# A change to a kernel

A Trainium2 kernel in raw Bass. Each change is traced through the code before it is run; then its result is given, and at the end why.

## The inputs

From the reference program:

~~~python
kernel_name = 'mk_macaron_d1_jaxref_r8_d6a8ef'
~~~

The reference program's inputs, by name, type and shape:

~~~text
L0_attn_x: float32 [8, 512, 128]
L0_attn_w_qkv: float32 [128, 384]
L0_attn_w_out: float32 [128, 128]
L0_attn_b_out: float32 [128]
L0_attn_gamma: float32 [128]
L0_attn_beta: float32 [128]
L0_ffn_ln_gamma: float32 [128]
L0_ffn_ln_beta: float32 [128]
L0_ffn_fc1_q: int32 [128, 512]
L0_ffn_fc1_scales: float32 [1, 512]
L0_ffn_fc1_bias: float32 [512]
L0_ffn_fc2_q: int32 [512, 128]
L0_ffn_fc2_scales: float32 [4, 128]
L0_ffn_fc2_bias: float32 [128]
~~~

## The kernel

This version passes the check below. Parts that the changes do not touch are left out, as marked.

~~~python
from contextlib import ExitStack
import concourse.bass as bass
from concourse import mybir
F32 = mybir.dt.float32
F32R = mybir.dt.float32r
I32 = mybir.dt.int32
ACT = mybir.ActivationFunctionType
ALU = mybir.AluOpType
P = 128
B, S, D = 8, 512, 128
H, HD = 16, 8
F = 512
TT = S // P
FT = F // P
HG = 4
NG = H // HG
NP, PH = NG // 2, 2 * HG
STEPS = NG * TT
ROW = P // HG
SLOTS = ROW // HD
QK_SCALES = (HD ** -0.5, 1.0)
VW = P // HG
HW = VW // 2
QB = S // VW
LN_EPS = 1e-5
KERN_EPS = 1e-6
ZERO_POINT = 128.0
FIRST_FILLS = ["hT", "fc1.0", "fc1.1", "fc1.2", "fc1.3", "fc2", "uT", "v", "k", "q"]
PRE_FILLS = ["hT", "fc1.0", "fc1.1", "fc1.2", "fc1.3", "fc2", "uT", "k", "q", "v"]
BESIDE = ["load_x", "xr", "x1_beta", "u_bias"]
POST_FILLS = ["hT", "fc1.0", "fc1.1", "fc1.2", "fc1.3", "fc2"]
FIRST_PARTS = [("k0", 0), ("q0", 0), ("q0", 1), ("k0", 1)]
PE_FIRST = [
# ... lines 34 to 41 left out
PE_BEGIN = ["first.k.1", "first.q.1", "pre.hT@1"]
PE_ORDER = [
# ... lines 44 to 60 left out
BARE_STEPS = (3, 4, 5, 6, 7, 8, 10)
PE_LAST = ([], [
    "post.fc2.0@-2", "post.fc2.1@-2", "post.fc2.2@-2", "last.op.0@-1", "last.op.1@-1", "post.fc2.3@-2", "warm_up.23@-1",
    "last.hT.0@-1", "last.fc1.0.0@-1", "last.fc1.1.0@-1", "last.fc1.2.0@-1", "last.hT.1@-1", "last.fc1.3.0@-1",
    "last.low.0.0@-1", "last.low.1.0@-1", "last.low.2.0@-1", "last.low.3.0@-1", "last.fc1.0.1@-1", "last.fc1.1.1@-1",
    "last.low.0.1@-1", "last.fc1.2.1@-1", "last.low.1.1@-1", "last.fc1.3.1@-1", "last.low.2.1@-1", "last.low.3.1@-1",
    "last.fc2.0.0@-1", "last.fc2.0.1@-1", "last.fc2.1.0@-1", "last.fc2.2.0@-1", "last.fc2.1.1@-1", "last.fc2.3.0@-1",
    "last.fc2.2.1@-1", "last.fc2.3.1@-1"
])
ACT_FIRST = [
    "pre.load_x", "weights.w1_hi", "first.hT.0", "first.hT.1", "first.fc1.0.1", "first.fc1.1.1",
    "first.fc1.2.1", "first.fc1.3.1", "pre.load_x@1", "first.uT.0", "first.k0.0", "first.uT.1",
    "first.t_u.0", "first.q0.0", "first.q0.1", "first.k0.1", "first.t_u.1", "first.v.1"
]
ACT_BEGIN = ["first.k.1", "first.q.1", "pre.hT@1"]
ACT_ORDER = [
    ["pre.fc1.0@1"],
    ["pre.fc1.1@1"],
# ... lines 79 to 93 left out
ACT_LAST = [
    "last.hT.0@-1", "last.hT.1@-1", "last.fc1.0.1@-1", "post.store@-2", "last.fc1.1.1@-1", "last.fc1.2.1@-1",
    "last.fc1.3.1@-1", "last.store.0@-1", "last.store.1@-1"
]
DVE_FIRST = [
    "weights.slots", "first.x_stats.0", "first.x_stats.1", "weights.w1", "first.x_apply.0", "weights.w1_lo", "first.hT.0",
    "first.x_apply.1", "first.hT.1", "weights.b1", "weights.w2", "weights.w_qkv", "first.xr.1", "first.x1.0",
    "first.x1_stats.0", "first.x1.1", "first.x1_stats.1", "first.u_apply.0", "pre.x_stats@1", "first.uT.0",
    "first.u_apply.1", "first.k0.0", "first.uT.1", "first.q0.0", "first.q0.1", "first.k0.1"
]
DVE_BEGIN = ["first.k_lo.1", "first.q_lo.1", "pre.hT@1"]
DVE_ORDER = [
    ["oT.1@-1", "den.1@-1"],
    ["a.1@-1", "post.out@-2", "aT@-1"],
    ["post.y@-1", "post.y_stats@-1"],
# ... lines 109 to 122 left out
DVE_LAST = [
# ... lines 124 to 128 left out
POOL_FIRST = [
# ... lines 130 to 132 left out
POOL_ORDER = [
# ... lines 134 to 150 left out
POOL_LAST = [
    "last.y_stats.0@-1", "last.y_stats.1@-1", "last.x2_stats.0@-1", "last.x2_stats.1@-1", "last.mix@-1"
]
def heads_of(g):
    return slice(PH * (g // 2) + g % 2, PH * (g // 2 + 1), 2)
def tasks(b, names):
    for entry in names:
        name, _, offset = entry.partition("@")
        stage, _, what = name.partition(".")
        batch = b + int(offset or 0)
        if 0 <= batch < B and ((stage, batch) not in (("pre", 0), ("post", B - 1)) or what in BESIDE):
            yield stage, what, batch
def build(nc, x, w_qkv, w_out, fc1_q, fc2_q, fc2_scales, columns, lines, out):
    x_rows = x.rearrange("b (p t) d -> b p t d", t=TT)
    out_rows = out.rearrange("b (p t) d -> b p t d", t=TT)
    with ExitStack() as ctx:
        def sb(name, shape, dtype=F32):
            return ctx.enter_context(nc.sbuf_tensor(name, shape, dtype))
        def psum(name, shape):
            return ctx.enter_context(nc.psum_tensor(name, shape, F32))
        def sem(name):
            return ctx.enter_context(nc.semaphore(name))
        ident = sb("ident", [P, P])
        w_raw = sb("w_raw", [P, 3 * D])
        w1, w2 = sb("w1", [P, F]), sb("w2", [P, FT, D])
        w1_int, w2_int = sb("w1_int", [P, F], I32), sb("w2_int", [P, FT, D], I32)
        s2_rows = sb("s2_rows", [P, FT, D])
        w1_hi, w1_lo = sb("w1_hi", [P, F], F32R), sb("w1_lo", [P, F], F32R)
# ... lines 179 to 184 left out
        s1_col, b1_col = col_consts[:, 0:FT], col_consts[:, FT:2 * FT]
        g_col, be_col = col_consts[:, 2 * FT:2 * FT + 1], col_consts[:, 2 * FT + 1:2 * FT + 2]
        b2_rows, gamma_rows, beta_rows, bo_rows = (rows4[:, i, :] for i in range(4))
        b1_sum, b2_quarter = sb("b1_sum", [P, FT]), sb("b2_quarter", [P, D])
        minus_half = sb("minus_half", [P, 2, TT])
        class Stage:
            def __init__(self, n, fills):
                self.fills = fills
                self.x = sb(f"{n}_x", [P, TT, D])
                self.h = sb(f"{n}_h", [P, TT, D])
                self.xr = sb(f"{n}_xr", [P, TT, D])
                self.t_hi, self.t_lo = sb(f"{n}_t_hi", [P, S], F32R), sb(f"{n}_t_lo", [P, S], F32R)
                self.y = sb(f"{n}_y", [P, FT, S])
                self.bank = psum(f"{n}_bank", [P, S])
                self.full, self.free = sem(f"{n}_bank_full"), sem(f"{n}_bank_free")
                self.mixed = sem(f"{n}_mixed")
                self.t_hi_in = sem(f"{n}_t_hi_in")
                self.full_a, self.free_a = sem(f"{n}_full_first_half"), sem(f"{n}_free_first_half")
                self.t_hi_a = sem(f"{n}_t_hi_first_half")
                self.rows, self.rows_by_t, self.res = sem(f"{n}_rows"), sem(f"{n}_rows_by_t"), sem(f"{n}_residual")
            def n(self, fill):
                return self.fills.index(fill) + 1
            def n_at_edge(self, fill):
                return (FIRST_FILLS if self.fills is PRE_FILLS else self.fills).index(fill) + 1
        class Norm:
            def __init__(self, n, twice):
                self.twice = twice
                self.stats, self.mv = sb(f"{n}_stats", [P, TT, 6]), sb(f"{n}_mv", [P, TT, 2])
                self.var, self.rs = sb(f"{n}_var", [P, 2, TT]), sb(f"{n}_rs", [P, 2, TT])
                self.minus_mean, self.shift = sb(f"{n}_minus_mean", [P, TT]), sb(f"{n}_shift", [P, 2, TT])
                self.mix = sb(f"{n}_mix", [P, 2, TT])
                self.counted = sem(f"{n}_counted")
                self.measured = sem(f"{n}_measured")
                self.var_in, self.rs_in = sem(f"{n}_var_in"), sem(f"{n}_rs_in")
                self.shift_in, self.mix_in = sem(f"{n}_shift_in"), sem(f"{n}_mix_in")
                self.half_in, self.mean_in = sem(f"{n}_half_in"), sem(f"{n}_mean_in")
                self.counted_a, self.measured_a = sem(f"{n}_counted_first_half"), sem(f"{n}_measured_first_half")
                self.var_a, self.rs_a = sem(f"{n}_var_first_half"), sem(f"{n}_rs_first_half")
        pre, post = Stage("pre", PRE_FILLS), Stage("post", POST_FILLS)
        norm_x, norm_x1 = Norm("norm_x", True), Norm("norm_x1", False)
        norm_y, norm_x2 = Norm("norm_y", False), Norm("norm_x2", True)
        def cols_of(h):
            return slice(S // 2 * h, S // 2 * (h + 1))
        def tiles_of(h):
            return range(TT // 2 * h, TT // 2 * (h + 1))
        def rows_in(h):
            return slice(TT // 2 * h, TT // 2 * (h + 1))
        def half_bank(st, h):
            return ((pre, post) if st is pre else (post, pre))[h].bank
        def turn_bank(st, h):
            return half_bank(pre, h) if st is pre else (pre.bank, o_bank[0])[h]
        def of_half(first, whole, h, b):
            return (first, 1) if h == 0 else (whole, b + 1)
        def filled(st, h, fill):
            n = st.n_at_edge(fill)
            return (st.full_a, n) if h == 0 else (st.full, len(st.fills) * (0 if st is pre else B - 1) + n)
        def emptied(st, h, fill):
            if st is post and fill.startswith("fc1"):
                return last_silu, int(fill[-1]) + 1
            if st is post and h == 1:
                return last_free, ("hT", "fc2").index(fill) + 1
            if h == 1 or fill.startswith("fc1"):
                return st.free, len(st.fills) * (0 if st is pre else B - 1) + st.n_at_edge(fill)
            return st.free_a, st.n(fill) - sum(f.startswith("fc1") for f in st.fills[:st.n(fill)])
        def free_before(st, b, fill):
            return len(st.fills) * b + st.n(fill) - 1
        def first_bank(i, h):
            return scores[1][:, h, cols_of(h)] if i == 0 else (scores[0][:, 0, :], o_bank[0])[h][:, cols_of(h)]
        def first_high(i):
            return (post.t_hi, post.t_lo)[i]
        def copied(g, b):
            return 64 * (b + 1 if g > 0 else b)
        t_u = sb("t_u", [P, S])
        u1, x1 = sb("u1", [P, TT, D]), sb("x1", [P, TT, D])
        x1_beta, u1_bias = sb("x1_beta", [P, 2, TT, D]), sb("u1_bias", [P, 2, TT, D])
# ... lines 260 to 268 left out
        y_rows = sb("y_rows", [P, TT, D])
# ... lines 270 to 275 left out
        wqkv_loaded, wo_loaded = sem("wqkv_loaded"), sem("wo_loaded")
        cols_loaded, rows_loaded = sem("cols_loaded"), sem("rows_loaded")
        b1_added, b1_link, b1_ready, b2_ready = sem("b1_added"), sem("b1_link"), sem("b1_ready"), sem("b2_ready")
        w_link, w2_link, wqk_link = sem("w_link"), sem("w2_link"), sem("wqk_link")
        w1_ready, w2_ready, wqkv_ready = sem("w1_ready"), sem("w2_ready"), sem("wqkv_ready")
        ident_ready, ident_zero, warm_ready, v_ready = sem("ident_ready"), sem("ident_zero"), sem("warm_ready"), sem("v_ready")
        x_loaded = sem("x_loaded")
        high_in = [sem("q_high_in"), sem("k_high_in")]
        qk_in = [sem(f"qk_in{g}") for g in range(NG)]
        slots_link, slots_ready, w_first_ready = sem("slots_link"), sem("slots_ready"), sem("w_first_ready")
        first_made, first_high_in, first_in = sem("first_made"), sem("first_high_in"), sem("first_in")
        v_in = sem("v_in")
        u_rows, u_rows_by_t, u_hi_in, u_lo_in = (sem("u_rows"), sem("u_rows_by_t"), sem("u_hi_in"),
                                                  sem("u_lo_in"))
        last_silu, last_free = sem("last_silu"), sem("last_bank_free_second_half")
        u_hi_a, u_lo_a, x_loaded_a = sem("u_hi_first_half"), sem("u_lo_first_half"), sem("x_loaded_first_half")
# ... lines 292 to 303 left out
        def rows_to(op, g, first):
            return op[first::2, g, :].bitcast(F32)
        def rows_of(i, parts, g):
            return qk_parts[i][ROW * g:ROW * (g + 1), parts, :].bitcast(F32)
        @block.sync
        def _(sp):
            sp.dma_start(pre.x[:, rows_in(1), :], x_rows[0][:, rows_in(1), :]).then_inc(x_loaded, 16)
            for dst, src, loaded in (
                (w1_int[:, :], fc1_q, w1_loaded),
                (w2_int[:, :, :], fc2_q.rearrange("(g p) n -> p g n", p=P), w2_loaded),
                (s2_rows[:, :, :], fc2_scales.unsqueeze(0).to_broadcast([P, FT, D]), w2_loaded),
                (w_raw[:, :], w_qkv, wqkv_loaded),
            ):
                sp.dma_start(dst, src).then_inc(loaded, 16)
            for j in range(HG):
                for pair in range(NP):
                    to, of = VW * j + 2 * HD * pair, HD * (PH * pair + 2 * j)
                    sp.dma_start(wo[to:to + 2 * HD, :], w_out[of:of + 2 * HD, :]).then_inc(wo_loaded, 16)
            def iteration(b):
                n, per = b + 1, len(PRE_FILLS)
                for g in range(NG):
                    if n > 0:
                        sp.wait_ge(scores_done[1], 2 * STEPS * b + 2 * TT * (g + 1))
                    if n == 0 and g == 0:
                        continue
                    if n == 0 and g == 1:
                        sp.wait_ge(*emptied(pre, 1, "k"))
                    elif g == 0:
                        sp.wait_ge(pre.free, per * n + pre.n("k"))
                    for i in range(2):
                        sp.dma_start(rows_to(k_op, g, i), rows_of(1, slice(0, 2), g)).then_inc(qk_in[g], 16)
                    if n == 0 and g == 1:
                        sp.wait_ge(*emptied(pre, 1, "q"))
                    elif g == 0:
                        sp.wait_ge(pre.free, per * n + pre.n("q"))
                    for i in range(2):
                        sp.dma_start(rows_to(q_op, g, i), rows_of(0, i, g).unsqueeze(1).to_broadcast([ROW, 2, S])
                                     ).then_inc(qk_in[g], 16)
            for b in range(-1, B - 1):
                iteration(b)
# ... lines 344 to 346 left out
            def next_fill(st, b, fill):
                if free_before(st, b, fill) > 0:
                    pe.wait_ge(st.free, free_before(st, b, fill))
            def warm_up(n):
                for _ in range(n):
                    mm(o_bank[1][:, 0:P], ident[:, :], ident[:, :], start=True, stop=True)
            def keep_warm(n):
                pe.wait_ge(pre.free, len(PRE_FILLS) * B)
                for _ in range(n):
                    mm(pre.bank[:, 0:P], ident[:, :], ident[:, :], start=True, stop=True)
            def transposes(st, b, rows, done):
                pe.wait_ge(done, b + 1)
                for t in range(TT):
                    last = transpose(st.bank[:, P * t:P * (t + 1)], rows[:, t, :], ident[:, :])
                last.then_inc(st.full, 1)
            def by_tokens(into, tokens, t, w, start, stop):
                for j in range(HG):
                    part = slice(P * t + VW * j, P * t + VW * (j + 1))
                    last = mm(into[VW * j:VW * (j + 1), P * t:P * (t + 1)], tokens[:, part], w, start=start, stop=stop)
                return last
            def two_products(into, w_hi, w_lo, t_hi):
                mm(into, w_hi, t_hi, start=True, stop=False)
                mm(into, w_lo, t_hi, start=False, stop=False)
            def ffn(st, b, what):
                if what == "hT":
                    next_fill(st, b, "hT")
                    if st is post:
                        pe.wait_ge(y_done, b + 1)
                    transposes(st, b, st.h, st.rows)
                elif what.startswith("fc1"):
                    f = int(what[-1])
                    cols, into = slice(P * f, P * (f + 1)), st.bank[:, :]
                    next_fill(st, b, what)
                    two_products(into, w1_hi[:, cols], w1_lo[:, cols], st.t_hi[:, :])
                    mm(into, w1_hi[:, cols], st.t_lo[:, :], start=False, stop=True).then_inc(st.full, 1)
                elif what.startswith("fc2"):
                    f = int(what[-1])
                    if f == 0:
                        next_fill(st, b, "fc2")
                    pe.wait_ge(st.free, len(st.fills) * b + st.n(f"fc1.{f}"))
                    for t in range(TT):
                        last = by_tokens(st.bank, st.y[:, f, :], t, w2[:, f, :], f == 0 and t == 0, f == FT - 1 and t == TT - 1)
                    if f == FT - 1:
                        last.then_inc(st.full, 1)
# ... lines 391 to 528 left out
            def bias_of_beta():
                pe.wait_ge(cols_loaded, 16)
                pe.wait_ge(w_link, 1)
                for f in range(FT):
                    last = mm(o_bank[0][:, f:f + 1], w1[:, P * f:P * (f + 1)], be_col, start=True, stop=True)
                last.then_inc(b1_added, 1)
            def work(b, names):
                for stage, what, tb in tasks(b, names):
                    if stage == "warm_up":
                        warm_up(int(what))
                    elif what == "b1":
                        bias_of_beta()
                    elif stage in ("first", "last"):
                        edge(pre if stage == "first" else post, tb, what[:-2], int(what[-1]))
                    else:
                        task(stage, what, tb)
# ... lines 545 to 560 left out
            work(B, early)
            step_values(B - 1, STEPS - 1)
            work(B, late)
        @block.scalar
        def _(act):
            activation = nc.scalar.activation
            act.dma_start(pre.x[:, rows_in(0), :], x_rows[0][:, rows_in(0), :]).then_inc(x_loaded_a, 16)
            act.dma_start(col_consts[:, :], columns.rearrange("(p n) -> p n", p=P)).then_inc(cols_loaded, 16)
            act.dma_start(rows4[:, :, :], lines.unsqueeze(0).to_broadcast([P, 4, D])).then_inc(rows_loaded, 16)
            def ffn(st, b, what):
                per = len(st.fills)
                if what == "hT":
                    act.wait_ge(st.full, per * b + st.n("hT"))
                    activation(st.t_hi[:, :], st.bank[:, :], ACT.Copy).then_inc(st.t_hi_in, 1)
                elif what.startswith("fc1"):
                    f = int(what[-1])
                    act.wait_ge(st.full, per * b + st.n(what))
                    activation(st.y[:, f, :], st.bank[:, :], ACT.Silu, bias=b1_sum[:, f:f + 1],
                               scale=s1_col[:, f:f + 1]).then_inc(st.free, 1)
            def task(stage, what, b):
                if stage == "pre":
                    per = len(PRE_FILLS)
                    if what == "uT":
                        act.wait_ge(pre.full, per * b + pre.n("uT"))
                        activation(pre.t_hi[:, :], pre.bank[:, :], ACT.Copy).then_inc(u_hi_in, 1)
                        activation(t_u[:, :], pre.bank[:, :], ACT.Copy).then_inc(pre.free, 1)
# ... lines 587 to 594 left out
                    elif what == "v":
                        if b > 0:
                            act.wait_ge(v_in, NG * b)
                        act.wait_ge(pre.full, per * b + pre.n("v"))
                        activation(v_rows[:, :, :], pre.bank[:, :].rearrange("p (t d) -> p t d", t=TT), ACT.Copy
                                   ).then_inc(pre.free, 1)
                    elif what == "load_x" and b > 0:
                        act.wait_ge(pre.rows, b)
                        act.wait_ge(pre.mixed, b)
                        act.dma_start(pre.x[:, :, :], x_rows[b]).then_inc(x_loaded, 16)
                    elif what in pre.fills:
                        ffn(pre, b, what)
                elif stage == "post":
                    if what == "y_apply":
                        act.wait_ge(norm_y.shift_in, b + 1)
                        for t in range(TT):
                            last = activation(y_rows[:, t, :], y_rows[:, t, :], ACT.Identity,
                                              bias=norm_y.shift[:, 0, t:t + 1], scale=norm_y.rs[:, 0, t:t + 1])
                        last.then_inc(yn_in, 1)
                    elif what == "store":
                        act.wait_ge(post.free, len(POST_FILLS) * b + post.n("fc2"))
                        act.dma_start(out_rows[b], o_rows[:, :, :]).then_inc(out_stored, 16)
                    elif what in post.fills:
# ... lines 618 to 653 left out
            def prepare_w1_hi():
                act.wait_ge(w_link, 1)
                act.wait_ge(cols_loaded, 16)
                activation(w1_hi[:, :], w1[:, :], ACT.Copy, scale=g_col).then_inc(w_link, 1)
            def work(b, names):
                for stage, what, tb in tasks(b, names):
                    if stage == "weights":
                        prepare_w1_hi()
                    elif stage in ("first", "last"):
                        edge(pre if stage == "first" else post, tb, what[:-2], int(what[-1]))
                    else:
                        task(stage, what, tb)
# ... lines 666 to 681 left out
        def _(dve):
            v = nc.vector
            def prepare_slots():
                dve.wait_ge(ident_ready, 1)
                by_slot = ident[:, :].rearrange("p (r c) -> p r c", c=SLOTS)
                v.tensor_reduce(low_slot[:, 0:1], by_slot[:, :, 1::2], mybir.AxisListType.XY, ALU.add)
                v.tensor_reduce(low_slot[:, 1:2], by_slot[:, :, 2:4], mybir.AxisListType.XY, ALU.add).then_inc(slots_link, 1)
                dve.wait_ge(slots_link, 1)
                for i in range(2):
                    v.tensor_scalar(sign_slot[:, i:i + 1], low_slot[:, i:i + 1], 2.0 * QK_SCALES[i], -QK_SCALES[i],
                                    ALU.mult, ALU.add).then_inc(slots_ready, 1)
                dve.wait_ge(slots_ready, 2)
                v.tensor_scalar(low_slot[:, 0:1], low_slot[:, 0:1], QK_SCALES[0], None, ALU.mult
                                ).then_inc(slots_ready, 1)
            def prepare_w1():
                dve.wait_ge(w1_loaded, 16)
                v.tensor_scalar(w1[:, :], w1_int[:, :], -ZERO_POINT, None, ALU.add).then_inc(w_link, 1)
            def prepare_w1_lo():
                dve.wait_ge(w_link, 2)
                v.scalar_tensor_tensor(w1_lo[:, :], w1[:, :], g_col, w1_hi[:, :].bitcast(F32),
                                       ALU.mult, ALU.subtract).then_inc(w1_ready, 1)
            def prepare_b1():
                dve.wait_ge(b1_added, 1)
                dve.wait_ge(cols_loaded, 16)
                v.tensor_tensor(b1_sum[:, :], o_bank[0][:, 0:FT], s1_col, ALU.mult).then_inc(b1_link, 1)
                dve.wait_ge(b1_link, 1)
                v.tensor_tensor(b1_sum[:, :], b1_sum[:, :], b1_col, ALU.add).then_inc(b1_ready, 1)
            def prepare_w2():
                dve.wait_ge(w2_loaded, 32)
                v.tensor_scalar(w2[:, :, :], w2_int[:, :, :], 0.25, -0.25 * ZERO_POINT, ALU.mult, ALU.add).then_inc(w2_link, 1)
                dve.wait_ge(w2_link, 1)
                v.tensor_tensor(w2[:, :, :], w2[:, :, :], s2_rows[:, :, :], ALU.mult).then_inc(w2_ready, 1)
# ... lines 714 to 728 left out
            def row_stats(norm, b, rows):
                for t in range(TT):
                    last = v.bn_stats(norm.stats[:, t, :], rows[:, t, :])
                last.then_inc(norm.counted, 1)
                dve.wait_ge(norm.counted, b + 1)
                if b > 0:
                    dve.wait_ge(norm.shift_in, b)
                    if norm.twice:
                        dve.wait_ge(norm.mix_in, 2 * b)
                for t in range(TT):
                    last = v.bn_aggr(norm.mv[:, t, :], norm.stats[:, t, :])
                last.then_inc(norm.measured, 1)
            def low_t(st, hi_in, count, done):
                dve.wait_ge(hi_in, count)
                v.tensor_tensor(st.t_lo[:, :], st.bank[:, :], st.t_hi[:, :].bitcast(F32), ALU.subtract
                                ).then_inc(done, 1)
            def task(stage, what, b):
# ... lines 746 to 763 left out
                    if b > 0:
                        dve.wait_ge(op_done, b)
                    v.transpose(aT[:, :], a_t[:, :, :, :, :].rearrange("p c a o d -> p (c a o d)")).then_inc(aT_in, 1)
                elif stage == "pre":
                    per = len(PRE_FILLS)
                    if what == "x_stats":
                        dve.wait_ge(x_loaded, 16 * (b + 1))
                        row_stats(norm_x, b, pre.x)
                    elif what == "hT":
                        low_t(pre, pre.t_hi_in, b + 1, pre.free)
                    elif what == "x1":
                        dve.wait_ge(pre.full, per * b + pre.n("fc2"))
                        dve.wait_ge(pre.res, b + 1)
                        if b > 0:
                            dve.wait_ge(x1_beta_in, b)
                            dve.wait_ge(u_rows, b)
                        v.tensor_tensor(x1[:, :, :], pre.bank[:, :].rearrange("p (t d) -> p t d", t=TT),
                                        pre.xr[:, :, :], ALU.add).then_inc(pre.free, 1)
                    elif what == "x1_stats":
                        dve.wait_ge(pre.free, per * b + pre.n("fc2"))
# ... lines 784 to 790 left out
                elif stage == "post":
# ... lines 792 to 800 left out
                    elif what == "x2":
                        dve.wait_ge(yg_in, b + 1)
                        dve.wait_ge(x1_beta_in, b + 1)
                        if b > 0:
                            dve.wait_ge(post.rows, b)
                            dve.wait_ge(post.res, b)
                        v.tensor_tensor(post.x[:, :, :], y_rows[:, :, :], x1_beta[:, b % 2, :, :], ALU.add
                                        ).then_inc(x2_done, 1)
                    elif what == "x2_stats":
                        dve.wait_ge(x2_done, b + 1)
                        row_stats(norm_x2, b, post.x)
                    elif what == "hT":
                        low_t(post, post.t_hi_in, b + 1, post.free)
                    elif what == "out":
                        dve.wait_ge(post.full, per * b + post.n("fc2"))
                        dve.wait_ge(post.res, b + 1)
                        if b > 0:
                            dve.wait_ge(out_stored, 16 * b)
                        v.tensor_tensor(o_rows[:, :, :], post.bank[:, :].rearrange("p (t d) -> p t d", t=TT),
                                        post.xr[:, :, :], ALU.add).then_inc(post.free, 1)
            def half_stats(norm, b, rows, h):
                for t in tiles_of(h):
                    last = v.bn_stats(norm.stats[:, t, :], rows[:, t, :])
                last.then_inc(norm.counted if h else norm.counted_a, 1)
                dve.wait_ge(*of_half(norm.counted_a, norm.counted, h, b))
                if b > 0:
                    dve.wait_ge(norm.shift_in, b)
                    if norm.twice:
                        dve.wait_ge(norm.mix_in, 2 * b)
                for t in tiles_of(h):
                    last = v.bn_aggr(norm.mv[:, t, :], norm.stats[:, t, :])
                last.then_inc(norm.measured if h else norm.measured_a, 1)
            def normalise(norm, b, dst, rows, i, done, by_t, h):
                dve.wait_ge(*of_half(norm.measured_a, norm.measured, h, b))
                dve.wait_ge(*of_half(norm.rs_a, norm.rs_in, h, b))
                for t in tiles_of(h):
                    v.tensor_scalar(dst[:, t, :], rows[:, t, :], norm.mv[:, t, 0:1], norm.rs[:, i, t:t + 1],
                                    ALU.subtract, ALU.mult).then_inc(by_t if t < TT - 1 else done, 1)
            def edge(st, b, what, h):
                cols, into, ts = cols_of(h), half_bank(st, h), rows_in(h)
                done = st.free_a if h == 0 else st.free if st is pre else last_free
                if what == "x_stats":
                    dve.wait_ge(*((x_loaded, 16) if h else (x_loaded_a, 16)))
                    half_stats(norm_x, b, pre.x, h)
                elif what == "x_apply" and st is pre:
                    normalise(norm_x, b, pre.h, pre.x, 1, pre.rows, pre.rows_by_t, h)
                elif what == "xr" and st is pre:
                    dve.wait_ge(pre.mixed, 1)
                    dve.wait_ge(rows_loaded, 16)
                    v.scalar_tensor_tensor(pre.xr[:, :, :], b2_rows.unsqueeze(1).to_broadcast([P, TT, D]), 0.25, pre.xr[:, :, :],
                                           ALU.mult, ALU.add).then_inc(pre.res, 1)
                elif what == "xr":
                    dve.wait_ge(norm_x2.mix_in, 2 * (b + 1))
                    dve.wait_ge(*of_half(x2_a, x2_done, h, b))
                    dve.wait_ge(b2_ready, 1)
                    dve.wait_ge(post.free, len(POST_FILLS) * b)
                    for t in tiles_of(h):
                        last = v.scalar_tensor_tensor(post.xr[:, t, :], post.x[:, t, :], norm_x2.mix[:, 0, t:t + 1],
                                                      b2_quarter[:, :], ALU.mult, ALU.add)
                    last.then_inc(post.mixed, 1)
                    dve.wait_ge(post.mixed, b + 1 + h)
                    for t in tiles_of(h):
                        last = v.tensor_scalar(post.xr[:, t, :], post.xr[:, t, :], norm_x2.mix[:, 1, t:t + 1], None, ALU.add)
                    last.then_inc(post.res, 1)
# ... lines 865 to 901 left out
                elif what == "y_apply":
                    dve.wait_ge(*of_half(norm_y.measured_a, norm_y.measured, h, b))
                    dve.wait_ge(rows_loaded, 16)
                    for t in tiles_of(h):
# ... lines 906 to 908 left out
                elif what == "x2":
                    dve.wait_ge(*((y_link, 1) if h else (y_link_a, 1)))
                    dve.wait_ge(*of_half(norm_y.rs_a, norm_y.rs_in, h, b))
                    dve.wait_ge(x1_beta_in, b + 1)
                    dve.wait_ge(post.rows, b)
                    dve.wait_ge(post.res, b)
                    for t in tiles_of(h):
                        last = v.scalar_tensor_tensor(post.x[:, t, :], y_rows[:, t, :], norm_y.rs[:, 0, t:t + 1],
                                                      x1_beta[:, b % 2, t, :], ALU.mult, ALU.add)
                    last.then_inc(x2_done if h else x2_a, 1)
                elif what == "x2_stats":
                    dve.wait_ge(*of_half(x2_a, x2_done, h, b))
                    half_stats(norm_x2, b, post.x, h)
                elif what == "x_apply":
                    normalise(norm_x2, b, post.h, post.x, 1, post.rows, post.rows_by_t, h)
                elif what == "out":
                    dve.wait_ge(*filled(post, h, "fc2"))
                    dve.wait_ge(post.res, b + 1 + h)
                    dve.wait_ge(out_stored, 16 * b)
                    v.tensor_tensor(o_rows[:, ts, :], into[:, cols].rearrange("p (t d) -> p t d", d=D), post.xr[:, ts, :],
                                    ALU.add).then_inc(done, 1)
            def work(b, names):
                prepare = {"slots": prepare_slots, "w1": prepare_w1, "w1_lo": prepare_w1_lo, "b1": prepare_b1, "w2": prepare_w2,
                           "w_qkv": prepare_qkv}
                for stage, what, tb in tasks(b, names):
                    if stage == "weights":
                        prepare[what]()
                    elif stage in ("first", "last"):
                        edge(pre if stage == "first" else post, tb, what[:-2], int(what[-1]))
                    else:
                        task(stage, what, tb)
# ... lines 940 to 953 left out
        def _(pool):
# ... lines 955 to 965 left out
            def prepare_b2():
                pool.wait_ge(rows_loaded, 16)
                p.tensor_scalar(b2_quarter[:, :], b2_rows, 0.25, 0.0, ALU.mult, ALU.add).then_inc(b2_ready, 1)
            def prepare_first():
                pool.wait_ge(wqkv_ready, 1)
                for to, of in ((first_hi, wqk_hi), (first_lo, wqk_lo)):
                    last = p.tensor_copy(to[:, :, :].rearrange("p i (r c) -> p i r c", c=SLOTS),
                                         of[:, :, 0:ROW].bitcast(F32).unsqueeze(3).to_broadcast([P, 2, ROW, SLOTS]))
                last.then_inc(w_first_ready, 1)
# ... lines 975 to 1003 left out
            def normalise(norm, b, dst, rows, i):
                pool.wait_ge(norm.shift_in, b + 1)
                for t in range(TT):
                    last = p.tensor_scalar(dst[:, t, :], rows[:, t, :], norm.rs[:, i, t:t + 1],
                                           norm.shift[:, i, t:t + 1], ALU.mult, ALU.add)
                return last
            def mix(norm, b):
                pool.wait_ge(norm.mean_in, b + 1)
                p.tensor_scalar(norm.var[:, 0, :], norm.mv[:, :, 1], 1.0, LN_EPS, ALU.mult, ALU.add).then_inc(norm.half_in, 1)
                pool.wait_ge(norm.half_in, 3 * b + 1)
                p.tensor_tensor(norm.rs[:, 0, :], norm.var[:, 0, :], minus_half[:, 0, :], ALU.pow).then_inc(norm.half_in, 1)
                pool.wait_ge(norm.half_in, 3 * b + 2)
                p.tensor_tensor(norm.shift[:, 0, :], norm.minus_mean[:, :], norm.rs[:, 0, :], ALU.mult
                                ).then_inc(norm.half_in, 1)
                p.tensor_scalar(norm.mix[:, 0, :], norm.rs[:, 0, :], 0.5, 1.0, ALU.mult, ALU.add).then_inc(norm.mix_in, 1)
                pool.wait_ge(norm.half_in, 3 * (b + 1))
                p.tensor_scalar(norm.mix[:, 1, :], norm.shift[:, 0, :], 0.5, 0.0, ALU.mult, ALU.add).then_inc(norm.mix_in, 1)
            def residual(norm, st, b):
                mix(norm, b)
                pool.wait_ge(norm.mix_in, 2 * (b + 1))
                if b > 0:
                    pool.wait_ge(st.free, len(st.fills) * (b - 1) + st.n("fc2"))
                for t in range(TT):
                    last = p.tensor_scalar(st.xr[:, t, :], st.x[:, t, :], norm.mix[:, 0, t:t + 1],
                                           norm.mix[:, 1, t:t + 1], ALU.mult, ALU.add)
                last.then_inc(st.mixed, 1)
                if st is pre and b == 0:
                    return
                if st is pre and b == 1:
                    prepare_b2()
                pool.wait_ge(st.mixed, b + 1)
                pool.wait_ge(b2_ready, 1)
                p.tensor_tensor(st.xr[:, :, :], st.xr[:, :, :], b2_quarter[:, :].unsqueeze(1).to_broadcast([P, TT, D]),
                                ALU.add).then_inc(st.res, 1)
            def task(stage, what, b):
                if stage == "v_in":
# ... lines 1040 to 1044 left out
                    else:
                        pool.wait_ge(pre.free, len(PRE_FILLS) * b + pre.n("v"))
                    if b > 0:
                        pool.wait_ge(pv_done, STEPS * (b - 1) + TT * (g + 1))
                    heads, first = heads_of(g), HW * (g % 2)
                    rows = v_rows[:, :, :].rearrange("p t (h d) -> p t h d", d=HD)[:, :, heads, :]
                    by_one = v_op[:, :, heads, first + HD:first + HD + 1].to_broadcast([P, TT, HG, HD])
                    p.tensor_tensor(v_op[:, :, heads, first:first + HD], rows, by_one, ALU.mult).then_inc(v_in, 1)
                elif stage == "pre":
                    if what == "x_stats":
                        deviations(norm_x, b)
                    elif what == "x_apply":
                        if b > 0:
                            pool.wait_ge(pre.full, len(PRE_FILLS) * (b - 1) + pre.n("hT"))
                        normalise(norm_x, b, pre.h, pre.x, 1).then_inc(pre.rows, 1)
                    elif what == "xr":
                        residual(norm_x, pre, b)
                    elif what == "uT":
                        pool.wait_ge(pre.free, len(PRE_FILLS) * b + pre.n("uT"))
                        p.tensor_tensor(pre.t_lo[:, :], t_u[:, :], pre.t_hi[:, :].bitcast(F32), ALU.subtract
                                        ).then_inc(u_lo_in, 1)
                    elif what == "x1_stats":
                        deviations(norm_x1, b)
                    elif what == "u_apply":
                        if b > 0:
                            pool.wait_ge(pre.full, len(PRE_FILLS) * (b - 1) + pre.n("uT"))
                            pool.wait_ge(u_bias_in, b)
                        normalise(norm_x1, b, u1, x1, 0).then_inc(u_rows, 1)
                    elif what == "x1_beta":
                        if b == 0:
                            pool.wait_ge(rows_loaded, 16)
                        pool.wait_ge(pre.free, len(PRE_FILLS) * b + pre.n("fc2"))
                        if b > 1:
                            pool.wait_ge(x2_done, b - 1)
# ... lines 1079 to 1081 left out
                elif stage == "post":
# ... lines 1083 to 1099 left out
                                        ).then_inc(yg_in, 1)
                    elif what == "x2_stats":
                        deviations(norm_x2, b)
                    elif what == "x_apply":
                        if b > 0:
                            pool.wait_ge(post.full, len(POST_FILLS) * (b - 1) + post.n("hT"))
                        normalise(norm_x2, b, post.h, post.x, 1).then_inc(post.rows, 1)
                    elif what == "xr":
                        residual(norm_x2, post, b)
            def work(b, names):
                for stage, what, tb in tasks(b, names):
                    if stage == "weights":
                        prepare_first()
                    elif (stage, what) == ("last", "mix"):
                        mix(norm_x2, tb)
                    elif stage in ("first", "last"):
                        norm = {"x_stats": norm_x, "x1_stats": norm_x1, "y_stats": norm_y, "x2_stats": norm_x2}[what[:-2]]
                        half_deviations(norm, tb, int(what[-1]))
                    else:
                        task(stage, what, tb)
# ... lines 1120 to 1124 left out
_INS = ['L0_attn_x', 'L0_attn_w_qkv', 'L0_attn_w_out', 'L0_ffn_fc1_q', 'L0_ffn_fc2_q', 'L0_ffn_fc2_scales']
_COLUMNS = ['L0_ffn_fc1_scales', 'L0_ffn_fc1_bias', 'L0_ffn_ln_gamma', 'L0_ffn_ln_beta']
_LINES = ['L0_ffn_fc2_bias', 'L0_attn_gamma', 'L0_attn_beta', 'L0_attn_b_out']
def kernel(**inputs):
# ... lines 1129 to 1134 left out
    def given(name, a):
        arrays[f"in_{name}_dram"] = a
        args.append(nc.dram_tensor(f"in_{name}_dram", a.shape, _mybir.dt.from_np(a.dtype), kind="ExternalInput").ap())
# ... lines 1138 to 1142 left out
    out = nc.dram_tensor("out_0_dram", (B, S, D), F32, kind="ExternalOutput").ap()
# ... lines 1144 to 1147 left out
~~~

## The check

Each version is built for the chip and then run in the instruction-level simulator with its race detector on. The run must end, and the outputs must be finite and agree with the reference within bounds. A version can fail by a data race, a semaphore race, a deadlock, NaN or inf, wrong values, a read of memory that it has not written, or a refusal by the build. The simulator fills memory that was never written with NaN and refuses most reads of bytes that still belong to an earlier tile. The race detector takes semaphore waits and drains, with what follows from them, as order. Queue order serves between TensorE's matmuls and transposes, except in the row-tile case below; on another engine it does not order a compute instruction's write after an earlier compute instruction's read, whatever the distance. It also counts as data races, when nothing orders them, two engines on one PSUM bank and 32-partition quadrant, reads included; two matmuls from different row tiles of one tiling mode into one bank and quadrant; and two Pool instructions in which different Q7 cores both read or both write the same 16 partitions, the cores being counted from each operand's start partition. A wait on an engine's compute instruction covers its earlier compute instructions. Most reads of SBUF or PSUM bytes last written under another tensor's name are refused, padding included.

## Change 1, to the kernel above

~~~diff
--- before.py
+++ after.py
@@ -68,8 +68,8 @@
     "last.fc2.2.1@-1", "last.fc2.3.1@-1"
 ])
 ACT_FIRST = [
-    "pre.load_x", "weights.w1_hi", "first.hT.0", "first.hT.1", "first.fc1.0.1", "first.fc1.1.1",
-    "first.fc1.2.1", "first.fc1.3.1", "pre.load_x@1", "first.uT.0", "first.k0.0", "first.uT.1",
+    "weights.w1_hi", "first.hT.0", "first.hT.1", "first.fc1.0.1", "first.fc1.1.1",
+    "first.fc1.2.1", "first.fc1.3.1", "first.uT.0", "first.k0.0", "first.uT.1",
     "first.t_u.0", "first.q0.0", "first.q0.1", "first.k0.1", "first.t_u.1", "first.v.1"
 ]
 ACT_BEGIN = ["first.k.1", "first.q.1", "pre.hT@1"]
@@ -97,9 +97,9 @@
 ]
 DVE_FIRST = [
     "weights.slots", "first.x_stats.0", "first.x_stats.1", "weights.w1", "first.x_apply.0", "weights.w1_lo", "first.hT.0",
-    "first.x_apply.1", "first.hT.1", "weights.b1", "weights.w2", "weights.w_qkv", "first.xr.1", "first.x1.0",
-    "first.x1_stats.0", "first.x1.1", "first.x1_stats.1", "first.u_apply.0", "pre.x_stats@1", "first.uT.0",
-    "first.u_apply.1", "first.k0.0", "first.uT.1", "first.q0.0", "first.q0.1", "first.k0.1"
+    "first.x_apply.1", "first.hT.1", "weights.b1", "weights.w2", "weights.w_qkv", "pre.x_stats@1", "first.xr.1", "first.x1.0",
+    "first.x1_stats.0", "first.x1.1", "first.x1_stats.1", "first.u_apply.0", "first.u_apply.1", "first.uT.0",
+    "first.k0.0", "first.uT.1", "first.q0.0", "first.q0.1", "first.k0.1"
 ]
 DVE_BEGIN = ["first.k_lo.1", "first.q_lo.1", "pre.hT@1"]
 DVE_ORDER = [
@@ -188,9 +188,9 @@
         b1_sum, b2_quarter = sb("b1_sum", [P, FT]), sb("b2_quarter", [P, D])
         minus_half = sb("minus_half", [P, 2, TT])
         class Stage:
-            def __init__(self, n, fills):
+            def __init__(self, n, fills, buffers):
                 self.fills = fills
-                self.x = sb(f"{n}_x", [P, TT, D])
+                self.two_x = [sb(f"{n}_x{i}", [P, TT, D]) for i in range(buffers)]
                 self.h = sb(f"{n}_h", [P, TT, D])
                 self.xr = sb(f"{n}_xr", [P, TT, D])
                 self.t_hi, self.t_lo = sb(f"{n}_t_hi", [P, S], F32R), sb(f"{n}_t_lo", [P, S], F32R)
@@ -202,6 +202,8 @@
                 self.full_a, self.free_a = sem(f"{n}_full_first_half"), sem(f"{n}_free_first_half")
                 self.t_hi_a = sem(f"{n}_t_hi_first_half")
                 self.rows, self.rows_by_t, self.res = sem(f"{n}_rows"), sem(f"{n}_rows_by_t"), sem(f"{n}_residual")
+            def x(self, b):
+                return self.two_x[b % len(self.two_x)]
             def n(self, fill):
                 return self.fills.index(fill) + 1
             def n_at_edge(self, fill):
@@ -220,7 +222,7 @@
                 self.half_in, self.mean_in = sem(f"{n}_half_in"), sem(f"{n}_mean_in")
                 self.counted_a, self.measured_a = sem(f"{n}_counted_first_half"), sem(f"{n}_measured_first_half")
                 self.var_a, self.rs_a = sem(f"{n}_var_first_half"), sem(f"{n}_rs_first_half")
-        pre, post = Stage("pre", PRE_FILLS), Stage("post", POST_FILLS)
+        pre, post = Stage("pre", PRE_FILLS, 2), Stage("post", POST_FILLS, 1)
         norm_x, norm_x1 = Norm("norm_x", True), Norm("norm_x1", False)
         norm_y, norm_x2 = Norm("norm_y", False), Norm("norm_x2", True)
         def cols_of(h):
@@ -279,7 +281,7 @@
         w_link, w2_link, wqk_link = sem("w_link"), sem("w2_link"), sem("wqk_link")
         w1_ready, w2_ready, wqkv_ready = sem("w1_ready"), sem("w2_ready"), sem("wqkv_ready")
         ident_ready, ident_zero, warm_ready, v_ready = sem("ident_ready"), sem("ident_zero"), sem("warm_ready"), sem("v_ready")
-        x_loaded = sem("x_loaded")
+        x_loaded = [sem(f"x_loaded{i}") for i in range(2)]
         high_in = [sem("q_high_in"), sem("k_high_in")]
         qk_in = [sem(f"qk_in{g}") for g in range(NG)]
         slots_link, slots_ready, w_first_ready = sem("slots_link"), sem("slots_ready"), sem("w_first_ready")
@@ -307,7 +309,7 @@
             return qk_parts[i][ROW * g:ROW * (g + 1), parts, :].bitcast(F32)
         @block.sync
         def _(sp):
-            sp.dma_start(pre.x[:, rows_in(1), :], x_rows[0][:, rows_in(1), :]).then_inc(x_loaded, 16)
+            sp.dma_start(pre.x(0)[:, rows_in(1), :], x_rows[0][:, rows_in(1), :]).then_inc(x_loaded[0], 16)
             for dst, src, loaded in (
                 (w1_int[:, :], fc1_q, w1_loaded),
                 (w2_int[:, :, :], fc2_q.rearrange("(g p) n -> p g n", p=P), w2_loaded),
@@ -315,6 +317,7 @@
                 (w_raw[:, :], w_qkv, wqkv_loaded),
             ):
                 sp.dma_start(dst, src).then_inc(loaded, 16)
+            sp.dma_start(pre.x(1)[:, :, :], x_rows[1]).then_inc(x_loaded[1], 16)
             for j in range(HG):
                 for pair in range(NP):
                     to, of = VW * j + 2 * HD * pair, HD * (PH * pair + 2 * j)
@@ -564,7 +567,7 @@
         @block.scalar
         def _(act):
             activation = nc.scalar.activation
-            act.dma_start(pre.x[:, rows_in(0), :], x_rows[0][:, rows_in(0), :]).then_inc(x_loaded_a, 16)
+            act.dma_start(pre.x(0)[:, rows_in(0), :], x_rows[0][:, rows_in(0), :]).then_inc(x_loaded_a, 16)
             act.dma_start(col_consts[:, :], columns.rearrange("(p n) -> p n", p=P)).then_inc(cols_loaded, 16)
             act.dma_start(rows4[:, :, :], lines.unsqueeze(0).to_broadcast([P, 4, D])).then_inc(rows_loaded, 16)
             def ffn(st, b, what):
@@ -598,10 +601,11 @@
                         act.wait_ge(pre.full, per * b + pre.n("v"))
                         activation(v_rows[:, :, :], pre.bank[:, :].rearrange("p (t d) -> p t d", t=TT), ACT.Copy
                                    ).then_inc(pre.free, 1)
-                    elif what == "load_x" and b > 0:
-                        act.wait_ge(pre.rows, b)
-                        act.wait_ge(pre.mixed, b)
-                        act.dma_start(pre.x[:, :, :], x_rows[b]).then_inc(x_loaded, 16)
+                    elif what == "load_x" and b > 1:
+                        if b > 1:
+                            act.wait_ge(pre.rows, b - 1)
+                            act.wait_ge(pre.mixed, b - 1)
+                        act.dma_start(pre.x(b)[:, :, :], x_rows[b]).then_inc(x_loaded[b % 2], 16)
                     elif what in pre.fills:
                         ffn(pre, b, what)
                 elif stage == "post":
@@ -767,8 +771,8 @@
                 elif stage == "pre":
                     per = len(PRE_FILLS)
                     if what == "x_stats":
-                        dve.wait_ge(x_loaded, 16 * (b + 1))
-                        row_stats(norm_x, b, pre.x)
+                        dve.wait_ge(x_loaded[b % 2], 16 * (b // 2 + 1))
+                        row_stats(norm_x, b, pre.x(b))
                     elif what == "hT":
                         low_t(pre, pre.t_hi_in, b + 1, pre.free)
                     elif what == "x1":
@@ -804,11 +808,11 @@
                         if b > 0:
                             dve.wait_ge(post.rows, b)
                             dve.wait_ge(post.res, b)
-                        v.tensor_tensor(post.x[:, :, :], y_rows[:, :, :], x1_beta[:, b % 2, :, :], ALU.add
+                        v.tensor_tensor(post.x(b)[:, :, :], y_rows[:, :, :], x1_beta[:, b % 2, :, :], ALU.add
                                         ).then_inc(x2_done, 1)
                     elif what == "x2_stats":
                         dve.wait_ge(x2_done, b + 1)
-                        row_stats(norm_x2, b, post.x)
+                        row_stats(norm_x2, b, post.x(b))
                     elif what == "hT":
                         low_t(post, post.t_hi_in, b + 1, post.free)
                     elif what == "out":
@@ -840,10 +844,10 @@
                 cols, into, ts = cols_of(h), half_bank(st, h), rows_in(h)
                 done = st.free_a if h == 0 else st.free if st is pre else last_free
                 if what == "x_stats":
-                    dve.wait_ge(*((x_loaded, 16) if h else (x_loaded_a, 16)))
-                    half_stats(norm_x, b, pre.x, h)
+                    dve.wait_ge(*((x_loaded[0], 16) if h else (x_loaded_a, 16)))
+                    half_stats(norm_x, b, pre.x(b), h)
                 elif what == "x_apply" and st is pre:
-                    normalise(norm_x, b, pre.h, pre.x, 1, pre.rows, pre.rows_by_t, h)
+                    normalise(norm_x, b, pre.h, pre.x(b), 1, pre.rows, pre.rows_by_t, h)
                 elif what == "xr" and st is pre:
                     dve.wait_ge(pre.mixed, 1)
                     dve.wait_ge(rows_loaded, 16)
@@ -855,7 +859,7 @@
                     dve.wait_ge(b2_ready, 1)
                     dve.wait_ge(post.free, len(POST_FILLS) * b)
                     for t in tiles_of(h):
-                        last = v.scalar_tensor_tensor(post.xr[:, t, :], post.x[:, t, :], norm_x2.mix[:, 0, t:t + 1],
+                        last = v.scalar_tensor_tensor(post.xr[:, t, :], post.x(b)[:, t, :], norm_x2.mix[:, 0, t:t + 1],
                                                       b2_quarter[:, :], ALU.mult, ALU.add)
                     last.then_inc(post.mixed, 1)
                     dve.wait_ge(post.mixed, b + 1 + h)
@@ -913,14 +917,14 @@
                     dve.wait_ge(post.rows, b)
                     dve.wait_ge(post.res, b)
                     for t in tiles_of(h):
-                        last = v.scalar_tensor_tensor(post.x[:, t, :], y_rows[:, t, :], norm_y.rs[:, 0, t:t + 1],
+                        last = v.scalar_tensor_tensor(post.x(b)[:, t, :], y_rows[:, t, :], norm_y.rs[:, 0, t:t + 1],
                                                       x1_beta[:, b % 2, t, :], ALU.mult, ALU.add)
                     last.then_inc(x2_done if h else x2_a, 1)
                 elif what == "x2_stats":
                     dve.wait_ge(*of_half(x2_a, x2_done, h, b))
-                    half_stats(norm_x2, b, post.x, h)
+                    half_stats(norm_x2, b, post.x(b), h)
                 elif what == "x_apply":
-                    normalise(norm_x2, b, post.h, post.x, 1, post.rows, post.rows_by_t, h)
+                    normalise(norm_x2, b, post.h, post.x(b), 1, post.rows, post.rows_by_t, h)
                 elif what == "out":
                     dve.wait_ge(*filled(post, h, "fc2"))
                     dve.wait_ge(post.res, b + 1 + h)
@@ -1024,7 +1028,7 @@
                 if b > 0:
                     pool.wait_ge(st.free, len(st.fills) * (b - 1) + st.n("fc2"))
                 for t in range(TT):
-                    last = p.tensor_scalar(st.xr[:, t, :], st.x[:, t, :], norm.mix[:, 0, t:t + 1],
+                    last = p.tensor_scalar(st.xr[:, t, :], st.x(b)[:, t, :], norm.mix[:, 0, t:t + 1],
                                            norm.mix[:, 1, t:t + 1], ALU.mult, ALU.add)
                 last.then_inc(st.mixed, 1)
                 if st is pre and b == 0:
@@ -1056,7 +1060,7 @@
                     elif what == "x_apply":
                         if b > 0:
                             pool.wait_ge(pre.full, len(PRE_FILLS) * (b - 1) + pre.n("hT"))
-                        normalise(norm_x, b, pre.h, pre.x, 1).then_inc(pre.rows, 1)
+                        normalise(norm_x, b, pre.h, pre.x(b), 1).then_inc(pre.rows, 1)
                     elif what == "xr":
                         residual(norm_x, pre, b)
                     elif what == "uT":
@@ -1103,7 +1107,7 @@
                     elif what == "x_apply":
                         if b > 0:
                             pool.wait_ge(post.full, len(POST_FILLS) * (b - 1) + post.n("hT"))
-                        normalise(norm_x2, b, post.h, post.x, 1).then_inc(post.rows, 1)
+                        normalise(norm_x2, b, post.h, post.x(b), 1).then_inc(post.rows, 1)
                     elif what == "xr":
                         residual(norm_x2, post, b)
             def work(b, names):
~~~

### Trace

1. The hunks, in order.
- ACT_FIRST drops `"pre.load_x"` and `"pre.load_x@1"`.
- DVE_FIRST moves `"pre.x_stats@1"` to before `"first.xr.1"`, and `"first.u_apply.1"` to before `"first.uT.0"`.
- `Stage` takes `buffers`. Its `x` becomes a method choosing `two_x[b % len]`; pre has 2 buffers, post has 1.
- `x_loaded` becomes two semaphores.
- SP loads the second half of batch 0 into `pre.x(0)` and, new, all of batch 1 into `pre.x(1)`. ACT's first-half load is renamed.
- `load_x` runs for b > 1 and waits for `b - 1` on `pre.rows` and `pre.mixed`.
- DVE and Pool uses of `x` are renamed; `x_stats` waits for `16 * (b // 2 + 1)`.

2. Names and space. The new tensors are `pre_x0`, `pre_x1` and `post_x0`, distinct from `x1` and `norm_x1_*`. `x_loaded0` and `x_loaded1` differ from `x_loaded_first_half`. One extra buffer is 4 * 128 * 4 = 2048 bytes per partition, and there is one more semaphore; growth is small and the total cannot be formed. No instance attribute `x` hides the method.

3. Counts on `x_loaded`.
- Batch 0: h = 0 waits on `x_loaded_a` 16, h = 1 on `x_loaded[0]` 16.
- Batch 1: `x_loaded[1]` 16, from SP.
- Batch 2: `x_loaded[0]` 32 (SP's 16 and ACT's 16). Batch 3: `x_loaded[1]` 32. Batch 7: 16 * 4 = 64, from batches 1, 3, 5 and 7.

Can two DMAs be in flight on one semaphore, which the Trainium skill's DMA page warns against? Load 2 waits for `pre.rows` 1, which DVE's last `x_apply` raises after its wait for 16. Load 3 waits for rows 2, which follows x_stats of batch 1. One DMA per semaphore is in flight, so the counts are exact.

4. Overwriting a buffer. Load 2 writes `pre.x(0)`. Its batch 0 readers are DVE `bn_stats`, DVE `x_apply` and Pool's residual. `act.wait_ge(pre.rows, b - 1)` = 1 is met by the t = 3 `tensor_scalar`, which covers every earlier DVE reader. `pre.mixed` 1 is the residual's last instruction. For load 7, rows 6 and mixed 6 mean batches 0 to 5 are finished, and batch 5 was the last user of `pre.x(1)`. Closed by these two waits. The positions of later `load_x` entries in ACT_ORDER are left out; batch 1 was loaded in ACT_FIRST, so the loop has to begin at batch 2, and a stray batch 1 entry would be skipped.

5. Can the earlier `pre.x_stats@1` hang DVE? It waits for `x_loaded[1]` 16, from an SP DMA behind no wait, for `counted` 2, which it raises itself, then for `norm_x.shift_in` 1 and `mix_in` 2. The next DVE entry, `first.xr.1`, waits for `pre.mixed` 1. Pool's `residual` raises that only after `pool.wait_ge(norm.mix_in, 2 * (b + 1))`, so Pool reaches `mix_in` 2 without any DVE entry from `xr.1` on. The batch 0 `shift_in` increment is in a left-out part (half_deviations). Batch 1's own increment comes after `measured`, so the first one must belong to batch 0's statistics, which DVE has already finished. No cycle is visible.

6. `norm_x.stats` and `mv` at the moved place. Do batch 1's `bn_stats` writes follow batch 0's `bn_aggr` reads? Queue order on DVE does not count. `first.x_apply.1` waits for `norm.measured` 1, covering both halves. The `bn_aggr` then overwrites `mv`, which DVE's own `x_apply.1` read. The old load supplied rows 1 here; that link is gone. `first.hT.1` still lies between: its low part needs ACT's high part, which needs PE's transposes of the rows that `x_apply.1` wrote, so its wait covers those reads. Pool's `mv` reads in `mix` precede `mix_in` 2.

7. Same `stats` question for b >= 2. Formerly `x_loaded` for b implied rows b, hence measured b. Now it implies only rows b - 1. What orders `bn_stats(2)` after `bn_aggr(1)`? DVE_BEGIN holds `pre.hT@1`, whose `dve.wait_ge(hi_in, count)` with count 2 follows PE's transposes, which follow `pre.rows` 2, Pool's `x_apply`, `shift_in` 2 and `measured` 2. The x_stats entries for batch 2 onward are in left-out DVE_ORDER lines, after DVE_BEGIN. ACT_ORDER opens with `pre.fc1.0@1`, so hT of batch b + 1 must precede that entry, while x_stats of batch b + 2 lies later in the same iteration. For batch 7 the cover is hT of batch 6.

8. Pool's own write-after-read, also formerly covered through the load. `deviations(norm_x, b)` writes `rs` and `shift`, which Pool's `normalise(b - 1)` read. Its wait on `measured` b + 1 follows DVE's x_stats(b), which follows hT(b - 1) as in step 7, hence rows b. For b >= 2 the link holds by that order.

9. Batch 1 on Pool is the sharper case. `residual` at b = 0 returns without waiting on `mixed`, after reading `norm.mix`; `mix(norm_x, 1)` overwrites `norm.mix`. `measured` 2 no longer implies mixed 1, since x_stats@1 now precedes `xr.1`. Is there another Pool wait? In the old DVE list x_stats@1 followed `first.u_apply.0`, which needs Pool's half deviations of x1. POOL_FIRST is unchanged and the old version ended, so those precede Pool's x_stats@1 and `xr@1`. They need `norm_x1` measured on DVE, after `x1.0`, after `pre.res`, after `xr.1`'s `dve.wait_ge(pre.mixed, 1)`. That chain supplies mixed 1. For later batches, `pool.wait_ge(st.mixed, b + 1)` inside `residual` covers it.

10. `u_apply.1` before `uT.0`. Its body is left out; it normalises x1's second half, so it needs statistics made by `x1_stats.1`, earlier on DVE, and Pool's second-half deviations. Could Pool wait on `uT.0` first? Printed Pool waits that could come early are, among others, on `pre.full` hT, `pre.free` fc2 (6) and `pre.mixed`; none of these needs `uT.0`. Delaying `uT.0` delays PE's first k product. POOL_FIRST's text is not printed, so this closes on the printed waits alone.

11. Waits removed with ACT's `load_x@1`: rows 1 and mixed 1, just before `first.uT.0`. The `uT` copies depend on the transposes of u, which depend on x1, `pre.res`, fc2 and hT, so both facts still reach ACT.

12. Reads of `pre.x(1)`: DVE waits for `x_loaded[1]`; Pool's `x_apply` waits for `shift_in` 2, and `mix` for `mean_in` 2, both after DVE's measurement. `post.x(b)` is always the one buffer, with the old waits on `post.rows` and `post.res`. `pre.rows` is raised by DVE in batch 0 and by Pool in batch 1, ordered by Pool's wait on `pre.full` 1, which follows rows 1.

13. Weighing. No fault is followed to a failure. The riskiest new access is `mix` of batch 1 over `norm_x.mix`, closed by DVE's `dve.wait_ge(pre.mixed, 1)` through the x1 statistics. Next is the later `bn_stats` write, closed by hT's `dve.wait_ge(hi_in, count)`, partly on left-out order. The forecast is a pass, the residual risk being a data race.

Verdict before the run: it passes the check (chance of passing: 86 in 100).

### Result

The version passed the check. It also gave the right result on a Trainium2 chip.

## Why change 1 passed

A near version failed with a semaphore race:

~~~text
SemaphoreRace: DVE (I-5217) waits for semaphore $188 x_loaded >= 16, which can be met by SP (I-52) (incremented it to 16) and also by SP (I-57) (incremented it to 32): on hardware the wait may pass after either.
~~~

From that version to this one:

~~~diff
--- before.py
+++ after.py
@@ -282,5 +282,5 @@
         w1_ready, w2_ready, wqkv_ready = sem("w1_ready"), sem("w2_ready"), sem("wqkv_ready")
         ident_ready, ident_zero, warm_ready, v_ready = sem("ident_ready"), sem("ident_zero"), sem("warm_ready"), sem("v_ready")
-        x_loaded = sem("x_loaded")
+        x_loaded = [sem(f"x_loaded{i}") for i in range(2)]
         high_in = [sem("q_high_in"), sem("k_high_in")]
         qk_in = [sem(f"qk_in{g}") for g in range(NG)]
@@ -310,5 +310,5 @@
         @block.sync
         def _(sp):
-            sp.dma_start(pre.x(0)[:, rows_in(1), :], x_rows[0][:, rows_in(1), :]).then_inc(x_loaded, 16)
+            sp.dma_start(pre.x(0)[:, rows_in(1), :], x_rows[0][:, rows_in(1), :]).then_inc(x_loaded[0], 16)
             for dst, src, loaded in (
                 (w1_int[:, :], fc1_q, w1_loaded),
@@ -318,5 +318,5 @@
             ):
                 sp.dma_start(dst, src).then_inc(loaded, 16)
-            sp.dma_start(pre.x(1)[:, :, :], x_rows[1]).then_inc(x_loaded, 16)
+            sp.dma_start(pre.x(1)[:, :, :], x_rows[1]).then_inc(x_loaded[1], 16)
             for j in range(HG):
                 for pair in range(NP):
@@ -606,5 +606,5 @@
                             act.wait_ge(pre.rows, b - 1)
                             act.wait_ge(pre.mixed, b - 1)
-                        act.dma_start(pre.x(b)[:, :, :], x_rows[b]).then_inc(x_loaded, 16)
+                        act.dma_start(pre.x(b)[:, :, :], x_rows[b]).then_inc(x_loaded[b % 2], 16)
                     elif what in pre.fills:
                         ffn(pre, b, what)
@@ -772,5 +772,5 @@
                     per = len(PRE_FILLS)
                     if what == "x_stats":
-                        dve.wait_ge(x_loaded, 16 * (b + 1))
+                        dve.wait_ge(x_loaded[b % 2], 16 * (b // 2 + 1))
                         row_stats(norm_x, b, pre.x(b))
                     elif what == "hT":
@@ -845,5 +845,5 @@
                 done = st.free_a if h == 0 else st.free if st is pre else last_free
                 if what == "x_stats":
-                    dve.wait_ge(*((x_loaded, 16) if h else (x_loaded_a, 16)))
+                    dve.wait_ge(*((x_loaded[0], 16) if h else (x_loaded_a, 16)))
                     half_stats(norm_x, b, pre.x(b), h)
                 elif what == "x_apply" and st is pre:
~~~

The easiest place to break was the completion count of the early batch 1 load. SP now issues `pre.x(0)[:, rows_in(1), :]` and `pre.x(1)[:, :, :]` with no wait between them. In the near version both raised one `x_loaded`, so the count could reach 16 through I-52 or through I-57, as the message says. The blamed wait is likely `first.x_stats.1`, which asked for `x_loaded` 16.

Here `[sem(f"x_loaded{i}") for i in range(2)]` gives each buffer its own count. Batch 0's second half raises `x_loaded[0]`, batch 1 raises `x_loaded[1]`, and the edge waits on `(x_loaded[0], 16)`. Later loads reuse a semaphore only after `act.wait_ge(pre.rows, b - 1)`. Load 2 needs rows 1, which lies behind the wait for 16. The waits are 16 and 32 for batches 0 and 2, and 16, 32, 48 and 64 for batches 1, 3, 5 and 7.

The message states the simulator's rule. The Trainium skill's page on DMA gives the chip's side: engines finish independently, so two DMAs in flight on one semaphore can fill each other's count. The near version on a chip: not run.

The starting kernel kept one semaphore safe because ACT issued load 1 only after `pre.rows` 1.

The trace in hindsight. The forecast was right. Step 3 decided it: it asked whether two DMAs can be in flight on one semaphore and closed that with exact counts. The near version's message bears it out.

Step 7 rested on left-out DVE_ORDER and ACT_ORDER lines, step 8 on the unseen body of `deviations`, and steps 9 and 10 on the unprinted POOL_FIRST. Step 4's claim that the loop "has to begin at batch 2" is also an inference.

The pass settles these doubts for the simulator: no deadlock from the earlier `pre.x_stats@1`, and no data race reported on `norm.stats`, `norm.mix` or the double-buffered `x`. The chip run shows a right result there, without showing the order of each pair.

To carry over. When a load is prefetched into a second buffer without the wait that used to separate it from the previous load, check that each load in flight that is waited for by itself has its own semaphore, and recount every wait per buffer.
